# A change to a kernel

A Trainium2 kernel in raw Bass. Each change is traced through the code before it is run; then its result is given, and at the end why.

## The inputs

The reference program's inputs, by name, type and shape:

~~~text
x: float32 [1, 128, 256]
ctx_768: float32 [1, 12544, 192]
L0_xattn_Wq: float32 [256, 256]
L0_xattn_bq: float32 [256]
L0_xattn_Wk: float32 [192, 256]
L0_xattn_bk: float32 [256]
L0_xattn_Wv: float32 [192, 256]
L0_xattn_bv: float32 [256]
L0_xattn_W1: float32 [256, 512]
L0_xattn_b1: float32 [512]
L0_xattn_W2: float32 [512, 256]
L0_xattn_b2: float32 [256]
L0_attn_c_attn_w: float32 [256, 768]
L0_attn_c_attn_b: float32 [768]
L0_attn_c_proj_w: float32 [256, 256]
L0_attn_c_proj_b: float32 [256]
L0_ffn_Wg: float32 [256, 8]
L0_ffn_bg: float32 [8]
L0_ffn_W1: float32 [8, 256, 1024]
L0_ffn_b1: float32 [8, 1024]
L0_ffn_W2: float32 [8, 1024, 256]
L0_ffn_b2: float32 [8, 256]
L1_xattn_Wq: float32 [256, 1024]
L1_xattn_Wk: float32 [192, 1024]
L1_xattn_Wv: float32 [192, 1024]
L1_xattn_Wo: float32 [1024, 256]
L1_xattn_bo: float32 [256]
L1_attn_W: float32 [256, 256]
L1_ffn_router_kernel_DE: float32 [256, 8]
L1_ffn_kernel_gating_EDF: float32 [8, 256, 512]
L1_ffn_kernel_up_EDF: float32 [8, 256, 512]
L1_ffn_kernel_down_EFD: float32 [8, 512, 256]
~~~

## The kernel

This version passes the check below. Parts that the changes do not touch are left out, as marked.

~~~python
from contextlib import ExitStack
import numpy as np
import concourse.bass as bass
from concourse import mybir
F32 = mybir.dt.float32
F16 = mybir.dt.float16
ALU = mybir.AluOpType
ACT = mybir.ActivationFunctionType
AX = mybir.AxisListType
P = 128
EPS = 1e-5
H = 16
VS = 32.0
EXP_SHIFT = 8 * 0.6931471805599453
VS16 = float(np.array([VS, VS], np.float16).view(np.float32)[0])
class Settle:
    def __init__(self, engine, sem):
        self.engine, self.sem, self.n = engine, sem, 0
    def __call__(self, ins):
        self.n += 1
        ins.then_inc(self.sem, 1)
        self.engine.wait_ge(self.sem, self.n)
def bc(ap, axis, shape):
    return ap.unsqueeze(axis).to_broadcast(shape)
def by_rows(region, a, n):
    return region[:, 0:a * n].rearrange("p (a n) -> p a n", a=a)
def perceiver_kernel(nc, d, out):
    _, N_TOK, D = d["x"].shape
    _, M, C = d["ctx_768"].shape
    NE = d["L0_ffn_Wg"].shape[1]
# ... lines 31 to 33 left out
    NT = M // P
    CH = 7
    NCH = NT // CH
    assert NT % CH == 0
    CW = CH * C
    MAXC = 448
    MAXB = 2
    CLEN = CH * P
    assert CLEN == MAXB * MAXC
    CB = C - P
    NF, NF1 = F0 // P, F1 // P
    with ExitStack() as ctx:
        def sb(name, shape, dt):
            return ctx.enter_context(nc.sbuf_tensor(name, shape, dt))
        def sem(name):
            return ctx.enter_context(nc.semaphore(name))
# ... lines 50 to 68 left out
        W = sb("W", [P, 15680], F32)
# ... lines 70 to 83 left out
        ps = ctx.enter_context(nc.psum_tensor("ps", [P, 8, 512], F32))
        col_in = att[:, 0:P]
        bk_scaled = small[:, 234:236]
        def dram(name, shape, dt=F16):
            return nc.dram_tensor(name, shape, dt, kind="Internal").ap()
# ... lines 89 to 96 left out
        POOL_SPLITS = 4
        COLS_IN, TAIL_IN, GATE_IN = 6 * 16, 14 * 16, 16 * 16
        PROJ_IN = (3 * 16, 6 * 16)
        WV_IN = (2 * 16, 4 * 16)
        REST_IN = (3 * 16, 4 * 16)
        def exp0_in(e):
            return 32 * (e // 3 + 1)
        dve_own, pool_own = sem("dve_own"), sem("pool_own")
        constants, rows_blank, keys_const = sem("constants"), sem("rows_blank"), sem("keys_const")
        col_blank, ident16_made, cols_turned, cols_made = (
            sem(n) for n in ("col_blank", "ident16_made", "cols_turned", "cols_made"))
        ctx_hi_cast, ctx_split = sem("ctx_hi_cast"), sem("ctx_split")
        ab_turned, lo_turned = sem("ab_turned"), sem("lo_turned")
        hi_out, b_out, lo_out = (sem(n) for n in ("hi_out", "b_out", "lo_out"))
        ln_var, ln_rstd, ln_xn, ln_turned, ln_made = (
            sem(n) for n in ("ln_var", "ln_rstd", "ln_xn", "ln_turned", "ln_made"))
        q_projected, q_hi, q_low, q_placed = (sem(n) for n in ("q_projected", "q_hi", "q_low", "q_placed"))
        wk_scaled, wk_made, wv_made = sem("wk_scaled"), sem("wk_made"), sem("wv_made")
        max_scored, max_reduced, max_copied, max_merged, maxima_made, shift_made, shift_turned, rows_made = (
            sem(n) for n in ("max_scored", "max_reduced", "max_copied", "max_merged", "maxima_made", "shift_made",
                             "shift_turned", "rows_made"))
        keys_summed, keys_hi, keys_low = (sem(n) for n in ("keys_summed", "keys_hi", "keys_low"))
        values_summed, values_hi, values_made = (sem(n) for n in ("values_summed", "values_hi", "values_made"))
        values0_summed, values0_out = sem("values0_summed"), sem("values0_out")
        scored, exped, low_made, weighed, att_made = (
            sem(n) for n in ("scored", "exped", "low_made", "weighed", "att_made"))
        outT_made, outT_turned = sem("outT_made"), sem("outT_turned")
        tail_blank = sem("tail_blank")
        step_pe, step_act, step_dve = sem("step_pe"), sem("step_act"), sem("step_dve")
        gate_in, gate_exped, gate_made, gate_pr = (sem(n) for n in ("gate_in", "gate_exped", "gate_made", "gate_pr"))
        x_made = sem("x_made")
        hid_summed, hid_made, hid_act, exp_summed, exp_added = (
            sem(n) for n in ("hid_summed", "hid_made", "hid_act", "exp_summed", "exp_added"))
        CL, row = {}, 0
        for name, n in (("L0_xattn_bq", 2), ("L0_xattn_bk", 2), ("L0_xattn_bv", 2), ("L0_xattn_b1", 4),
                        ("L0_attn_c_attn_b", 4), ("L0_ffn_b1", NE * F0 // P)):
            CL[name] = row
            row += n
        BR = {name: n for n, name in enumerate(("L0_xattn_b2", "L0_attn_c_attn_b", "L0_attn_c_proj_b",
                                                "L1_xattn_bo", "L0_ffn_bg"))}
        def col(name, i):
            return cols[:, CL[name] + i:CL[name] + i + 1]
        def row_select(name):
            return ident[0:8, BR[name]:BR[name] + 1].to_broadcast([8, P])
        class XA:
            pass
        L0, L1 = XA(), XA()
        L0.n, L0.dh, L0.hp, L0.inner = 0, 16, 8, 256
        L0.wq, L0.wk, L0.wv = W[:, 0:512], W[:, 512:1024], W[:, 1024:1536]
        L0.wk16 = wv16[:, :, 256:512]
# ... lines 147 to 149 left out
        L0.dram = dram("keys0_hi", (256, M)), dram("keys0_low", (256, M))
        L0.every, L0.shift_rows = 8, slice(96, 128)
        L1.n, L1.dh, L1.hp, L1.inner = 1, 64, 2, 1024
        L1.wq, L1.wk = W[:, 0:2048], W[:, 2048:4096]
        L1.wv, L1.wo = stage[:, 0:2048], stage[:, 2048:4096]
        L1.wk16 = spare.rearrange("p (a n) -> p a n", a=4)
        L1.running = W[:, 7168:14336].bitcast(F16).rearrange("p (h k) -> p h k", h=H)
        L1.k_parts = ([p16_flat[:, n * CLEN:(n + 1) * CLEN] for n in range(4)]
                      + [W[:, 14784 + 448 * n:14784 + 448 * (n + 1)].bitcast(F16) for n in range(2)])
        L1.copied = [r.bitcast(F16) for r in (att[:, 0:448], att[:, 448:896], W[:, 14336:14784])]
        L1.dram = dram("keys1_hi", (1024, M)), dram("keys1_low", (1024, M))
        L1.every, L1.shift_rows = 4, slice(64, 96)
        for L in (L0, L1):
            L.nI = L.inner // P
            L.nB = NCH * L.nI
        L0.k0, L1.k0 = 0, L0.nB
        L0.gw, L1.gw = 256, 512
        L1.vw, L1.per_bank = 2 * L1.dh + 2, 3
        QUERIES = (1, 2)
        W1_OFF, W2_OFF, CA_OFF = 7616, 8640, 9664
        def wview(off, a, b):
            return W[:, off:off + a * b].rearrange("p (a b) -> p a b", a=a)
        def v_tile(n):
            w = 8 * L1.vw
            return v16[:, n % 2 * w:(n % 2 + 1) * w].rearrange("p (h c) -> p h c", h=8)
# ... lines 175 to 180 left out
        def turns_of(L):
            turns = [("ab", 0, 0), ("lo", 0, 0)] if L is L0 else []
            turns.append(("keys", 0, 0))
            for b in range(L.nB):
# ... lines 185 to 195 left out
        TURNS = (turns_of(L0), turns_of(L1))
        def is_direct(L, c, h):
            return (h + c) % L.every == 1
        N_RED, N_COP, N_MRG, PREV = {}, {}, {}, {}
        for L in (L0, L1):
            for c in range(NCH):
                for h in range(H):
                    begun = any((L.n, k, h) in N_COP for k in range(c))
                    if is_direct(L, c, h):
                        N_RED[L.n, c, h] = len(N_RED) + 1
                    else:
                        N_COP[L.n, c, h] = len(N_COP) + 1
                        if begun:
                            N_MRG[L.n, c, h] = len(N_MRG) + 1
                            PREV[L.n, c, h] = max(k for k in range(c) if (L.n, k, h) in N_COP)
        def n_max(L, c, h):
            return (L.n * NCH + c) * H + h + 1
        def k_part(L, b, part):
            return L.k_parts[2 * ((L.k0 + b) % 3) + part]
        def part_stores(L, c):
            last = L.k0 + (c + 1) * L.nI - 1
            return [16 * ((last - n) // 3 + 1) for n in range(3)]
# ... lines 218 to 222 left out
                return [(hi_out, n + 1), (b_out, n + 1)]
            if kind == "lo":
                return [(lo_out, n + 1)]
            if kind == "keys":
                return [(keys_low, L.k0 + n + 1)]
            if kind == "values":
                return [(values0_out, 2 * n + h + 1)]
            if is_direct(L, n, h):
                return [(max_reduced, N_RED[L.n, n, h])]
            return [(max_copied, N_COP[L.n, n, h])]
        KW0 = [r.bitcast(F16).rearrange("p (s k) -> p s k", s=8) for r in (stage[:, 0:3584], W[:, 1536:5120])]
        p_whole = [p16_flat.bitcast(F32), W[:, 5568:7616]]
        VW0 = L0.dh + 1
        VT0, VROW = H * VW0, CH * H * VW0 + 16
        VPARTS = ((0, 4), (4, CH))
        v_out = spare.bitcast(F32)
        v_in = [W[:, 11200 + n * VROW:11200 + (n + 1) * VROW] for n in range(2)]
        values_dram = dram("values0", (NCH, P, VROW), F32)
        O0_BANK, T0_BANK = 6, 7
        KW1 = [[W[:, o:o + 3584].bitcast(F16).rearrange("p (h k) -> p h k", h=8) for o in (7168 * n, 7168 * n + 3584)]
               for n in range(2)]
        V1_BANK, O1_BANK = 4, 5
        def n_scored1(g, t, j):
            return 2 * NT + (g * NT + t) * 2 + j + 1
        def out_cols(h):
            o = (h % L1.per_bank) * L1.vw
            return ps[:, O1_BANK + h // L1.per_bank, o:o + L1.vw]
        def p_split(part, b, j):
            o = (2 * part + b) * 1024 + j * 512
            return p16_flat[:, o:o + 512]
        EXPERT0 = (stage[:, 0:4096], W[:, 11200:15296], W[:, 0:4096])
        halves = [t[:, n * (M // 2):(n + 1) * (M // 2)].bitcast(F32) for n in range(2) for t in (ctxT_a_hi, ctxT_a_lo, ctxT_b)]
        EXPERT1 = [r[:, 0:3072] for r in halves] + [W[:, 0:3072], W[:, 3072:6144]]
        wa, wr = by_rows(W[:, 14336:14848], 2, D), by_rows(W[:, 14848:14864], 2, NE)
        sa_attT = scratch[:, 0:2 * P].rearrange("p (a q) -> p a q", a=2)
        ff_hT = scratch[:, 256:256 + 4 * P].rearrange("p (a q) -> p a q", a=4)
        qkT = scratch[:, 0:512].rearrange("p (a q) -> p a q", a=4)
        v_tok = scratch[:, 512:768]
        sa_spread = scratch[:, 768:768 + 2048].rearrange("p (h q) -> p h q", h=H)
        sa_probT = scratch[:, 768:768 + 2048].rearrange("p (h q) -> p h q", h=H)
        sa_prob = scratch[:, 2816:2816 + 2048].rearrange("p (h q) -> p h q", h=H)
        wT = scratch[0:8, 4480:4480 + P]
        hT2 = [scratch[:, 1024 * n:1024 * (n + 1)].rearrange("p (f q) -> p f q", f=NF) for n in range(2)]
# ... lines 266 to 274 left out
        D_AT, D_HID, D_SPREAD, D_CENTRED, D_PT, D_ATT, D_VCEN, D_VROWS = range(1, 9)
        def sync(sp):
            def load_blocks(s, region, src):
                a, n = src.shape[0] // P, src.shape[1]
                sp.dma_start(by_rows(region, a, n), src.rearrange("(a p) n -> p a n", p=P)).then_inc(s, 16)
            def load_split(s, region, src):
                n = src.shape[1]
                sp.dma_start(region[:, 0:n], src[0:P, :]).then_inc(s, 16)
                sp.dma_start(region[0:CB, n:2 * n], src[P:C, :]).then_inc(s, 16)
            ctx_dram = d["ctx_768"][0].rearrange("(p t) c -> p (t c)", p=P)
            def load_chunk(c):
                if c >= 3:
                    sp.wait_ge(ctx_hi_cast, c - 2)
                    sp.wait_ge(ctx_split, c - 2)
                sp.dma_start(ctx32[c % 3], ctx_dram[:, c * CW:(c + 1) * CW]).then_inc(ld_ctx[c % 3], 16)
            def store_keys(L, b):
                c, i = b // L.nI, b % L.nI
                n = L.k0 + b
                rows, ks = slice(i * P, (i + 1) * P), slice(c * CLEN, (c + 1) * CLEN)
                sp.wait_ge(keys_hi, n + 1)
                sp.dma_start(L.dram[0][rows, ks], k_part(L, b, 0)).then_inc(st_hi[n % 3], 16)
                sp.wait_ge(keys_low, n + 1)
                sp.dma_start(L.dram[1][rows, ks], k_part(L, b, 1)).then_inc(st_low[n % 3], 16)
            def wait_stores(L, c):
                for n, value in enumerate(part_stores(L, c)):
                    sp.wait_ge(st_hi[n], value)
                    sp.wait_ge(st_low[n], value)
            def load_keys0(c):
                wait_stores(L0, c)
                if c >= 2:
                    sp.wait_ge(scored, 2 * (c - 1) * CH)
                for r, part in enumerate((0, 1, 0)):
                    src = L0.dram[part][:, c * CLEN:(c + 1) * CLEN].rearrange("(s p) k -> p s k", p=32)
                    sp.dma_start(KW0[c % 2][32 * r:32 * (r + 1), :, :], src).then_inc(ld_keys[c % 2], 16)
            def store_values(c):
                for u, (a, b) in enumerate(VPARTS):
                    own = slice(a * VT0, b * VT0 if u == 0 else VROW)
                    sp.wait_ge(values0_out, 2 * c + u + 1)
                    sp.dma_start(values_dram[c, :, own], v_out[:, own]).then_inc(st_val[u], 16)
            def load_values0(c):
                for u in range(2):
                    sp.wait_ge(st_val[u], 16 * (c + 1))
                if c >= 2:
                    sp.wait_ge(weighed, (c - 1) * CH)
                sp.dma_start(v_in[c % 2], values_dram[c]).then_inc(ld_val[c % 2], 16)
            def load_keys1(n):
                g, c = n // NCH, n % NCH
                wait_stores(L1, c)
                if n >= 2:
                    sp.wait_ge(scored, n_scored1((n - 2) // NCH, ((n - 2) % NCH + 1) * CH - 1, 1))
                both, hi = KW1[n % 2]
                ks, rows = slice(c * CLEN, (c + 1) * CLEN), slice(g * 512, (g + 1) * 512)
                for dst, part in ((both[0:64, :, :], 0), (both[64:P, :, :], 1), (hi[0:64, :, :], 0)):
                    src = L1.dram[part][rows, ks].rearrange("(h p) k -> p h k", p=64)
                    sp.dma_start(dst, src).then_inc(ld_keys[n % 2], 16)
# ... lines 330 to 371 left out
            def load_expert0(e):
                region = EXPERT0[e % 3]
                load_blocks(ld_exp[e % 3], region[:, 0:2048], d["L0_ffn_W1"][e])
                load_blocks(ld_exp[e % 3], region[:, 2048:4096], d["L0_ffn_W2"][e])
            for c in range(2, NCH):
                load_keys0(c)
                load_values0(c)
            sp.wait_ge(scored, 2 * NT)
            load_expert0(0)
            load_expert0(2)
            sp.wait_ge(weighed, NT)
            load_expert0(1)
            for e in range(1, NE + 1):
# ... lines 385 to 395 left out
            def load_expert1(e):
                region = EXPERT1[e]
                load_blocks(ld_exp1[e], region[:, 0:1024], d["L1_ffn_kernel_gating_EDF"][e])
                load_blocks(ld_exp1[e], region[:, 1024:2048], d["L1_ffn_kernel_up_EDF"][e])
                load_blocks(ld_exp1[e], region[:, 2048:3072], d["L1_ffn_kernel_down_EFD"][e])
# ... lines 401 to 413 left out
            for n in range(2, 2 * NCH):
                load_keys1(n)
                if n == NCH + NCH // 2 + 2:
                    sp.wait_ge(values_summed, NT + NT // 2)
                    for e in range(3):
                        load_expert1(e)
            sp.wait_ge(scored, n_scored1(1, (NCH - 1) * CH - 1, 1))
            for e in (6, 7):
                load_expert1(e)
            sp.wait_ge(values_summed, 2 * NT)
            for e in (3, 4, 5):
                load_expert1(e)
# ... lines 426 to 430 left out
            def rsqrt_var(k):
                rstd = small[:, 8:9]
                pool.wait_ge(ln_var, k + 1)
                pool.tensor_tensor(rstd, rstd, minus_half[:, :], ALU.pow).then_inc(ln_rstd, 1)
            def split_weights16(w, dst, n):
                top, rest = w[:, 0:n], w[0:CB, n:2 * n]
                settle(pool.tensor_scalar(top, top, VS, None, ALU.mult))
                settle(pool.tensor_copy(dst[:, 0, :], top))
                settle(pool.tensor_tensor(dst[:, 1, :], top, dst[:, 0, :], ALU.subtract))
                settle(pool.tensor_scalar(rest, rest, VS, None, ALU.mult))
                settle(pool.tensor_copy(dst[0:CB, 2, :], rest))
                settle(pool.tensor_tensor(dst[0:CB, 3, :], rest, dst[0:CB, 2, :], ALU.subtract))
                return pool.tensor_copy(dst[CB:P, 2, :], rest)
# ... lines 444 to 537 left out
        def tensor(pe):
            def mm(out_, lhsT, rhs, start, stop, **kw):
                return pe.matmul(out_, lhsT, rhs, start=start, stop=stop, **kw)
            def turn_xn(k, bank):
                pe.wait_ge(ln_xn, k + 1)
                pe.transpose(ps[:, bank, 0:P], xn[:, 0:P], ident[:, :])
                pe.transpose(ps[:, bank, P:2 * P], xn[:, P:2 * P], ident[:, :]).then_inc(ln_turned, 1)
            def project_q(L):
                wq = by_rows(L.wq, 2, L.inner)
                pe.wait_ge(ld_w, PROJ_IN[L.n])
                pe.wait_ge(ln_made, 1 if L is L0 else 4)
                for i in range(L.nI):
                    o = ps[:, 7, i * P:(i + 1) * P] if L is L0 else ps[:, 6 + i // 4, i % 4 * P:(i % 4 + 1) * P]
                    for a in range(2):
                        ins = mm(o, wq[:, a, i * P:(i + 1) * P], xnT[:, a, :], a == 0, a == 1)
                    if L is L0 or i == L.nI - 1:
                        ins.then_inc(q_projected, 1)
            def turn_ab(c, slot):
                c16 = ctx16[c % 4]
                hi, b = (ps[:, 2 * slot + n, :].bitcast(F16) for n in range(2))
                pe.wait_ge(ctx_split, c + 1)
                for t in range(CH):
                    pe.transpose(hi[:, t * P:(t + 1) * P], c16[:, t, 0:P], ident16[:, :])
                for t in range(CH):
                    s = slice(t * P, (t + 1) * P)
                    pe.transpose(b[0:CB, s], c16[:, t, P:C], ident16[:, :])
                    ins = pe.transpose(b[CB:P, s], c16[:, t, C + P:2 * C], ident16[:, :])
                ins.then_inc(ab_turned, 1)
            def turn_lo(c, slot):
                lo = ps[:, 2 * slot, :].bitcast(F16)
                for t in range(CH):
                    ins = pe.transpose(lo[:, t * P:(t + 1) * P], ctx16[c % 4][:, t, C:C + P], ident16[:, :])
                ins.then_inc(lo_turned, 1)
# ... lines 571 to 587 left out
            def score_maxima(L, c, h, slot):
                b = c * L.nI + h // L.hp
                pe.wait_ge(keys_hi, L.k0 + b + 1)
                hs = slice(h * P, (h + 1) * P)
                for n in range(MAXB):
                    ins = mm(ps[:, 2 * slot + n, 0:MAXC], q_max[:, hs],
                             k_part(L, b, 0)[:, n * MAXC:(n + 1) * MAXC], True, True)
                ins.then_inc(max_scored, 1)
            def value_products(o, ks, vs):
                mm(o, ctxT_a_hi[:, ks], wv16[:, 0, vs], True, False)
                mm(o, ctxT_a_hi[:, ks], wv16[:, 1, vs], False, False)
                mm(o, ctxT_a_lo[:, ks], wv16[:, 0, vs], False, False)
                mm(o, ctxT_b[:, ks], wv16[:, 2, vs], False, False)
                return mm(o, ctxT_b[:, ks], wv16[:, 3, vs], False, True)
            def values0(c, u, slot):
                pe.wait_ge(wv_made, 1)
                a, b = VPARTS[u]
                for t in range(a, b):
                    k = c * CH + t
                    ins = value_products(ps[:, 2 * slot + (t - a) // 2, (t - a) % 2 * L0.gw:((t - a) % 2 + 1) * L0.gw],
                                         slice(k * P, (k + 1) * P), slice(0, L0.gw))
                ins.then_inc(values0_summed, 1)
            def first_pass(L):
                for i, (kind, n, h) in enumerate(TURNS[L.n]):
                    for left in turn_left(L, i - 4):
                        pe.wait_ge(*left)
                    if i == 3:
                        pe.wait_ge(q_low, 4) if L is L1 else pe.wait_ge(q_hi, 2)
                    if kind == "ab":
                        turn_ab(n, i % 4)
# ... lines 618 to 624 left out
                    elif kind == "values":
                        values0(n, h, i % 4)
                    else:
                        if n == 0:
                            pe.wait_ge(q_hi, h // L.hp + 1 if L is L0 else 4)
                        score_maxima(L, n, h, i % 4)
                pe.wait_ge(shift_made, L.n + 1)
                bank = O0_BANK if L is L0 else O1_BANK
                mm(ps[L.shift_rows, bank, 0:P], shift_pair, ident[:, :], True, True).then_inc(shift_turned, 1)
            def score0(t, j):
                n, c = 2 * t + j, t // CH
                bank = n % 3 * 2
                if n >= 3:
                    pe.wait_ge(exped, n - 2)
                if t % CH == 0 and j == 0:
                    pe.wait_ge(ld_keys[c % 2], 48 * (c // 2 + 1))
                own = slice(t % CH * P, (t % CH + 1) * P)
                for i in range(4):
                    s = 4 * j + i
                    ins = mm(ps[:, bank + i // 2, i % 2 * 256:(i % 2 + 1) * 256], KW0[c % 2][:, s, own],
                             q_one[:, s * 256:(s + 1) * 256], True, True)
                ins.then_inc(scored, 1)
            def weigh0(t):
                c = t // CH
                pe.wait_ge(exped, 2 * t + 2)
                if t % CH == 0:
                    pe.wait_ge(ld_val[c % 2], 16 * (c // 2 + 1))
                for k in range(4):
                    for i in range(4):
                        h = 4 * k + i
                        v0 = t % CH * VT0 + h * VW0
                        ins = mm(ps[32 * i:32 * (i + 1), O0_BANK, k * P:(k + 1) * P], v_in[c % 2][:, v0:v0 + 32],
                                 p_whole[t % 2][:, h * P:(h + 1) * P], t == 0 and k == 0, t == NT - 1,
                                 skip_group_check=True)
                ins.then_inc(weighed, 1)
            def attend0():
                first_pass(L0)
                pe.wait_ge(keys_const, 1)
                pe.wait_ge(q_placed, 1)
                pe.wait_ge(rows_made, 1)
                for t in range(NT + 1):
                    if t < NT:
                        for j in range(2):
                            score0(t, j)
                    if t:
                        weigh0(t - 1)
                pe.wait_ge(outT_made, 1)
                for k in range(4):
                    ins = pe.transpose(ps[:, T0_BANK, k * P:(k + 1) * P], att[:, 512 + k * P:512 + (k + 1) * P],
                                       ident[:, :])
                ins.then_inc(outT_turned, 1)
            def score1(g, t, j):
                i, n = (g * NT + t) * 2 + j, g * NCH + t // CH
                bank = i % 4
                if i >= 4:
                    pe.wait_ge(low_made, i - 3)
                if t % CH == 0 and j == 0:
                    pe.wait_ge(ld_keys[n % 2], 48 * (NCH // 2) + 48 * (n // 2 + 1))
                own = slice(t % CH * P, (t % CH + 1) * P)
                both, hi = KW1[n % 2]
                for k in range(4):
                    hh = 4 * j + k
                    qs = slice((8 * g + hh) * P, (8 * g + hh + 1) * P)
                    o = ps[:, bank, k * P:(k + 1) * P]
                    mm(o, both[:, hh, own], q_one[:, qs], True, False)
                    ins = mm(o, hi[:, hh, own], q_two[:, qs], False, True)
                ins.then_inc(scored, 1)
            def weigh1(g, t):
                i, b = g * NT + t, t % 2
                pe.wait_ge(exped, n_scored1(g, t, 1))
                pe.wait_ge(values_made, i + 1)
                pe.wait_ge(low_made, 2 * i + 2)
                if t == 0 and g:
                    pe.wait_ge(att_made, 2)
                v4 = v_tile(i)
                kw = dict(skip_group_check=True)
                for h in range(8):
                    o = out_cols(h)
                    hh = slice(h % 4 * P, (h % 4 + 1) * P)
                    mm(o, p_split(0, b, h // 4)[:, hh], v4[:, h, :], t == 0 and h % L1.per_bank == 0, False, **kw)
                    ins = mm(o[:, 0:L1.dh + 2], p_split(1, b, h // 4)[:, hh], v4[:, h, 0:L1.dh + 2], False,
                             t == NT - 1, **kw)
                ins.then_inc(weighed, 1)
            def attend1():
                first_pass(L1)
                pe.wait_ge(wv_made, 2)
                pe.wait_ge(keys_const, 3)
                for g in range(2):
                    for t in range(NT + 1):
                        if t < NT:
                            if g or t:
                                pe.wait_ge(values_made, g * NT + t)
                            value_products(ps[:, V1_BANK, 0:L1.gw], slice(t * P, (t + 1) * P),
                                           slice(g * L1.gw, (g + 1) * L1.gw)).then_inc(values_summed, 1)
                            if g == 0 and t == 0:
                                pe.wait_ge(q_placed, 2)
                                pe.wait_ge(rows_made, 2)
                            for j in range(2):
                                score1(g, t, j)
                        if t:
                            weigh1(g, t - 1)
            pe.wait_ge(constants, 1)
            pe.wait_ge(ld_bias, COLS_IN)
            pe.transpose(ps[:, 7, 0:P], col_in, ident[:, :]).then_inc(cols_turned, 1)
            pe.wait_ge(cols_made, 1)
            pe.wait_ge(ident16_made, 1)
            attend0()
            pe.wait_ge(att_made, 1)
            pe.wait_ge(ld_bias, TAIL_IN)
            pe.wait_ge(ld_w2, REST_IN[0])
            for i in range(2):
                ins = pe.transpose(ps[:, 0, i * P:(i + 1) * P], att[:, i * P:(i + 1) * P], ident[:, :])
            ins.then_inc(step_pe, 1)
            pe.wait_ge(step_dve, D_AT)
# ... lines 739 to 804 left out
            def down0(e):
                b = e % 2
                w2 = by_rows(EXPERT0[e % 3][:, 2048:4096], NF, D)
                pe.wait_ge(hid_made, 2 * (e + 1))
                if e >= 2:
                    pe.wait_ge(exp_added, e - 1)
                for f in range(NF):
                    ins = mm(ps[:, 6 + b, 0:D], hT2[b][:, f, :], w2[:, f, :], f == 0, f == NF - 1)
                ins.then_inc(exp_summed, 1)
# ... lines 814 to 851 left out
            def hidden1(e):
                b = e % 2
                region = EXPERT1[e]
                pe.wait_ge(ld_exp1[e], 48)
                if e >= 2:
                    pe.wait_ge(hid_made, 2 * NE + e - 1)
                for o, w in ((ps[:, 2 + 2 * b, :], by_rows(region[:, 0:1024], 2, F1)),
                             (ps[:, 3 + 2 * b, :], by_rows(region[:, 1024:2048], 2, F1))):
                    for f in range(NF1):
                        for a in range(2):
                            ins = mm(o[:, f * P:(f + 1) * P], w[:, a, f * P:(f + 1) * P], xnT[:, a, :], a == 0, a == 1)
                    ins.then_inc(hid_summed, 1)
            def down1(e):
                b = e % 2
                wdn = by_rows(EXPERT1[e][:, 2048:3072], NF1, D)
                pe.wait_ge(hid_made, 2 * NE + e + 1)
                if e >= 2:
                    pe.wait_ge(exp_added, NE + e - 1)
                for f in range(NF1):
                    ins = mm(ps[:, 6 + b, 0:D], fuse[b][:, f, :], wdn[:, f, :], f == 0, f == NF1 - 1)
                ins.then_inc(exp_summed, 1)
# ... lines 873 to 877 left out
        def scalar(act):
            def exp(out_, in_, scale=1.0):
                return act.activation(out_, in_, ACT.Exp, scale=scale)
            def copy_xnT(k, bank):
                act.wait_ge(ln_turned, k + 1)
                act.copy(xnT[:, :, :], ps[:, bank, 0:2 * P].rearrange("p (a b) -> p a b", a=2)).then_inc(ln_made, 1)
            def cast_chunk(c):
                act.wait_ge(ld_ctx[c % 3], 16 * (c // 3 + 1))
                if c >= 4:
                    act.wait_ge(lo_turned, c - 3)
                act.copy(ctx16[c % 4][:, :, 0:C],
                         ctx32[c % 3].rearrange("p (t c) -> p t c", t=CH)).then_inc(ctx_hi_cast, 1)
            def keys_out(L, b, slot):
# ... lines 891 to 897 left out
                if L is L0:
                    i = b % L.nI
                    ins = act.activation(dst, src, ACT.Identity, bias=bk_scaled[:, i:i + 1])
                else:
                    ins = act.copy(dst, src)
                ins.then_inc(keys_hi, 1)
            def copy_maxima(L, c, h, slot):
                src = ps[:, 2 * slot:2 * slot + 2, 0:MAXC]
                act.wait_ge(max_scored, n_max(L, c, h))
                if m := N_MRG.get((L.n, c, h)):
                    if m > 3:
                        act.wait_ge(max_merged, m - 3)
                    dst = L.copied[m % 3]
                else:
                    dst = L.running[:, h, :]
                act.copy(dst.rearrange("p (n k) -> p n k", n=MAXB), src).then_inc(max_copied, 1)
            def first_pass(L):
                for i, (kind, n, h) in enumerate(TURNS[L.n]):
                    if kind == "ab":
                        if n + 2 < NCH:
                            cast_chunk(n + 2)
                        act.wait_ge(ab_turned, n + 1)
                        act.copy(ctxT_a_hi[:, n * CLEN:(n + 1) * CLEN],
                                 ps[:, i % 4 * 2, :].bitcast(F16)[:, 0:CLEN]).then_inc(hi_out, 1)
                    elif kind == "keys":
                        keys_out(L, n, i % 4)
                    elif kind == "max" and not is_direct(L, n, h):
                        copy_maxima(L, n, h, i % 4)
            def attend0():
                first_pass(L0)
                for t in range(NT):
                    for j in range(2):
                        n = 2 * t + j
                        act.wait_ge(scored, n + 1)
                        if t >= 2:
                            act.wait_ge(weighed, t - 1)
                        exp(p_whole[t % 2][:, j * 1024:(j + 1) * 1024].rearrange("p (b k) -> p b k", b=2),
                            ps[:, n % 3 * 2:n % 3 * 2 + 2, :], 1.0 / VS).then_inc(exped, 1)
            def attend1():
                first_pass(L1)
                for n, value in enumerate(part_stores(L1, NCH - 1)):
                    act.wait_ge(st_hi[n], value)
                    act.wait_ge(st_low[n], value)
                for g in range(2):
                    for t in range(NT):
                        i = g * NT + t
                        for j in range(2):
                            bank = (2 * i + j) % 4
                            act.wait_ge(scored, n_scored1(g, t, j))
                            if i >= 2:
                                act.wait_ge(weighed, NT + i - 1)
                            exp(p_split(0, t % 2, j), ps[:, bank, :], 1.0 / VS)
                            exp(ps[:, bank, :], ps[:, bank, :], 1.0 / VS).then_inc(exped, 1)
            def copy_attT(n, dst, bank, value):
                nb = -(-n // 4)
                w = min(n, 4) * P
                act.wait_ge(step_pe, value)
                return act.copy(dst.rearrange("p (b i) q -> p b (i q)", b=nb), ps[:, bank:bank + nb, 0:w])
            def gate(k, second):
                act.wait_ge(gate_pr, 1 if k == 0 else 2)
                exp(g_pr, g_pr).then_inc(gate_exped, 1)
                if second:
                    act.wait_ge(gate_pr, 3)
                    exp(g_pr, g_pr).then_inc(gate_exped, 1)
            act.wait_ge(cols_turned, 1)
            act.copy(cols[:, :], ps[:, 7, 0:P]).then_inc(cols_made, 1)
            cast_chunk(0)
            cast_chunk(1)
            copy_xnT(0, 6)
            attend0()
            copy_xnT(1, 0)
            act.wait_ge(step_pe, PE_V)
            act.copy(v_tok, ps[:, 2, 0:D]).then_inc(step_act, 1)
            act.wait_ge(step_dve, D_CENTRED)
            exp(sa_prob, sa_prob).then_inc(step_act, 1)
            act.wait_ge(step_pe, PE_PT)
            act.copy(sa_probT[:, 0:8, :].rearrange("p (b j) q -> p b (j q)", b=2), ps[:, 0:2, :]).then_inc(step_act, 1)
            copy_attT(2, sa_attT, 5, PE_AT2).then_inc(step_act, 1)
            copy_xnT(2, 0)
            gate(0, False)
            act.wait_ge(step_pe, PE_WT)
            act.copy(wT, ps[0:8, 2, 0:P]).then_inc(step_act, 1)
            def gelu0(e):
                b = e % 2
                for k in range(NF // 4):
                    act.wait_ge(hid_summed, 2 * e + k + 1)
                    if e >= 2:
                        act.wait_ge(exp_summed, e - 1)
                    for j in range(4):
                        f = 4 * k + j
                        ins = act.activation(hT2[b][:, f, :], ps[:, 2 + 2 * b + k, j * P:(j + 1) * P],
                                             ACT.Gelu_apprx_tanh, bias=col("L0_ffn_b1", e * NF + f))
                    ins.then_inc(hid_made, 1)
# ... lines 991 to 994 left out
            wk_b = L1.wk[0:CB, 1024:2048]
            act.activation(L1.wk16[:, 0, :], L1.wk[:, 0:1024], ACT.Copy, scale=VS)
            act.activation(L1.wk16[0:CB, 2, :], wk_b, ACT.Copy, scale=VS)
            act.activation(L1.wk16[CB:P, 2, :], wk_b, ACT.Copy, scale=VS).then_inc(wk_scaled, 1)
            copy_xnT(3, 6)
            act.wait_ge(q_projected, 3)
# ... lines 1001 to 1003 left out
            for j in range(2):
                rows = slice(64 * j, 64 * (j + 1))
                act.activation(by_head[rows, :, :, j, :], q4[rows], ACT.Copy, scale=0.125).then_inc(q_hi, 1)
            attend1()
            copy_attT(8, attT1, 1, PE_AT3).then_inc(step_act, 1)
            copy_xnT(4, 0)
            act.wait_ge(step_dve, D_VCEN)
            exp(prob, prob).then_inc(step_act, 1)
            act.wait_ge(step_pe, PE_VT)
            act.copy(probT, ps[:, 2, 0:P])
            act.copy(va_rows, ps[0:1, 2, P:4 * P]).then_inc(step_act, 1)
            copy_xnT(5, 0)
            gate(1, True)
# ... lines 1017 to 1022 left out
        def vector(dve):
            settle = Settle(dve, dve_own)
            def ts(out_, a, s1, s2, op0, op1=None):
                if op1 is None:
                    return dve.tensor_scalar(out_, a, s1, None, op0)
                return dve.tensor_scalar(out_, a, s1, s2, op0, op1)
            def tt(out_, a, b, op):
                return dve.tensor_tensor(out_, a, b, op)
            def layernorm(k):
                stats, mv, rstd = small[:, 0:6], small[:, 6:8], small[:, 8:9]
                settle(dve.bn_stats(stats, x[:, :]))
                settle(dve.bn_aggr(mv, stats))
                ts(rstd, mv[:, 1:2], EPS, None, ALU.add).then_inc(ln_var, 1)
                dve.wait_ge(ln_rstd, k + 1)
                ts(xn[:, :], x[:, :], mv[:, 0:1], rstd, ALU.subtract, ALU.mult).then_inc(ln_xn, 1)
            def residual(bank, value, n):
                dve.wait_ge(step_pe, value)
                tt(x[:, :], ps[:, bank, 0:D], x[:, :], ALU.add).then_inc(x_made, 1)
                dve.wait_ge(x_made, n)
            def split_chunk(c):
                whole = ctx32[c % 3].rearrange("p (t c) -> p t c", t=CH)
                dve.wait_ge(ld_ctx[c % 3], 16 * (c // 3 + 1))
                dve.wait_ge(ctx_hi_cast, c + 1)
                tt(ctx16[c % 4][:, :, C:2 * C], whole, ctx16[c % 4][:, :, 0:C], ALU.subtract).then_inc(ctx_split, 1)
            def keys_low_out(L, b, slot):
                n = L.k0 + b
# ... lines 1049 to 1053 left out
                if L is L0:
                    i = b % L.nI
                    ins = dve.scalar_tensor_tensor(out=low, in0=src, scalar=bk_scaled[:, i:i + 1], in1=hi,
                                                   op0=ALU.add, op1=ALU.subtract)
                else:
                    ins = tt(low, src, hi, ALU.subtract)
                ins.then_inc(keys_low, 1)
            def merge(L, c, h):
                m = N_MRG[L.n, c, h]
                dve.wait_ge(max_copied, N_COP[L.n, c, h])
                if before := N_MRG.get((L.n, PREV[L.n, c, h], h)):
                    dve.wait_ge(max_merged, before)
                tt(L.running[:, h, :], L.running[:, h, :], L.copied[m % 3], ALU.max).then_inc(max_merged, 1)
            def first_pass(L):
                turns = TURNS[L.n]
                settle(dve.memset(mpart, -3e38))
                for i in range(len(turns) + 2):
                    kind, n, h = turns[i] if i < len(turns) else ("end", 0, 0)
                    if kind == "ab":
                        if n + 2 < POOL_SPLITS:
# ... lines 1074 to 1097 left out
                for _ in range(4):
                    w //= 2
                    settle(tt(L.running[:, :, 0:w], L.running[:, :, 0:w], L.running[:, :, w:2 * w], ALU.max))
                dve.tensor_reduce(mpart[:, :, 4], L.running[:, :, 0:w], AX.X, ALU.max).then_inc(maxima_made, 1)
                dve.wait_ge(maxima_made, L.n + 1)
                settle(dve.tensor_reduce(mx_all, mpart, AX.X, ALU.max))
                settle(ts(mx_all, mx_all, -1.0 / VS, EXP_SHIFT, ALU.mult, ALU.add))
                settle(dve.tensor_copy(shift_hi, mx_all))
                dve.tensor_copy(shift_pair[:, 0:H], shift_hi)
                tt(shift_pair[:, H:2 * H], mx_all, shift_hi, ALU.subtract).then_inc(shift_made, 1)
                rows, bank = L.shift_rows, O0_BANK if L is L0 else O1_BANK
                dve.wait_ge(shift_turned, L.n + 1)
                dve.wait_ge(rows_blank, 2 * L.n + 1)
                tt((q_one if L is L0 else q_two)[rows, :].rearrange("p (h q) -> p h q", h=H),
                   bc(ps[rows, bank, 0:P], 1, [32, H, P]), bc(by16[rows, :], 2, [32, H, P]), ALU.mult).then_inc(rows_made, 1)
            def place_q0():
                dve.wait_ge(q_projected, 2)
                for g in range(2):
                    settle(ts(qT[:, g, :], ps[:, 7, g * P:(g + 1) * P], col("L0_xattn_bq", g), 0.25, ALU.add, ALU.mult))
                    settle(dve.tensor_copy(q_part[:, g, :], qT[:, g, :]))
                    tt(q_rest[:, g, :], qT[:, g, :], q_part[:, g, :], ALU.subtract)
                    tt(q_max[:, g * 1024:(g + 1) * 1024].rearrange("p (h q) -> p h q", h=8),
                       bc(q_part[:, g, :], 1, [P, 8, P]), bc(head16[:, :], 2, [P, 8, P]), ALU.mult).then_inc(q_hi, 1)
            def values0_copy(c, u, slot):
                a, b = VPARTS[u]
                src = ps[:, 2 * slot:2 * slot + 2, :].rearrange("p b (h c) -> p (b h) c", c=L0.dh)
                dst = v_out[:, a * VT0:b * VT0].rearrange("p (h c) -> p h c", c=VW0)
                dve.wait_ge(values0_summed, 2 * c + u + 1)
                if c:
                    dve.wait_ge(st_val[u], 16 * c)
                dve.tensor_copy(dst[:, :, 0:L0.dh], src[:, 0:(b - a) * H, :]).then_inc(values0_out, 1)
            def split_values1(i):
                v4 = v_tile(i)
                vp = ps[:, V1_BANK, 0:L1.gw].rearrange("p (h c) -> p h c", h=8)
                dve.wait_ge(values_summed, i + 1)
                if i >= 2:
                    dve.wait_ge(weighed, NT + i - 1)
                dve.tensor_copy(v4[:, :, 0:L1.dh], vp).then_inc(values_hi, 1)
                dve.wait_ge(values_hi, i + 1)
                tt(v4[:, :, L1.dh + 2:L1.vw], vp, v4[:, :, 0:L1.dh], ALU.subtract).then_inc(values_made, 1)
            def normalise0():
                dve.wait_ge(weighed, NT)
                dve.tensor_copy(att[:, 512:1024], ps[:, O0_BANK, :]).then_inc(outT_made, 1)
                dve.wait_ge(outT_turned, 1)
                o = ps[:, T0_BANK, :].rearrange("p (h c) -> p h c", h=H)
                inv = small[:, 16:32]
                settle(ts(inv, o[:, :, L0.dh], VS, None, ALU.mult))
                settle(dve.reciprocal(inv, inv))
                tt(att[:, 0:D].rearrange("p (h c) -> p h c", h=H), o[:, :, 0:L0.dh], bc(inv, 2, [P, H, L0.dh]),
                   ALU.mult).then_inc(att_made, 1)
            def normalise1(g):
                dh, vw, gw, per = L1.dh, L1.vw, L1.gw, L1.per_bank
                inv = small[:, 224:232]
                dve.wait_ge(weighed, NT + (g + 1) * NT)
                for h0 in range(0, 8, per):
                    nh = min(per, 8 - h0)
                    o = ps[:, O1_BANK + h0 // per, 0:nh * vw].rearrange("p (h c) -> p h c", h=nh)
                    a = att[:, g * gw + h0 * dh:g * gw + (h0 + nh) * dh].rearrange("p (h c) -> p h c", h=nh)
                    i = inv[:, h0:h0 + nh]
                    ts(i, o[:, :, dh], VS, None, ALU.mult)
                    settle(dve.tensor_copy(a, o[:, :, 0:dh]))
                    dve.reciprocal(i, i)
                    settle(tt(a, o[:, :, dh + 2:vw], a, ALU.add))
                    ins = tt(a, a, bc(i, 2, [P, nh, dh]), ALU.mult)
                ins.then_inc(att_made, 1)
                dve.wait_ge(att_made, g + 2)
            def attend0():
                first_pass(L0)
                dve.memset(bias_rows, 0.0).then_inc(tail_blank, 1)
                normalise0()
            def attend1():
                first_pass(L1)
                for g in range(2):
                    for t in range(NT):
                        i = g * NT + t
                        split_values1(i)
                        for j in range(2):
                            dve.wait_ge(exped, n_scored1(g, t, j))
                            tt(p_split(1, t % 2, j), ps[:, (2 * i + j) % 4, :], p_split(0, t % 2, j),
                               ALU.subtract).then_inc(low_made, 1)
                    normalise1(g)
            def gate(k, bank, second):
                mxe, tot, rank = small[:, 256:257], small[:, 257:258], small[:, 264:272]
                grid, eq = small[:, 272:336], small[:, 336:400]
                g3, q3 = (t.rearrange("p (e j) -> p e j", e=NE) for t in (grid, eq))
                logits = ps[:, bank, 0:NE]
                dve.wait_ge(gate_in, k + 1)
                settle(dve.tensor_reduce(mxe, logits, AX.X, ALU.max))
                ts(g_pr, logits, mxe, None, ALU.subtract).then_inc(gate_pr, 1)
                dve.wait_ge(gate_exped, k + 1)
                settle(dve.tensor_reduce(tot, g_pr, AX.X, ALU.add))
                settle(dve.reciprocal(tot, tot))
                settle(ts(g_pr, g_pr, tot, None, ALU.mult))
                pj, pe_ = bc(g_pr, 1, [P, NE, NE]), bc(g_pr, 2, [P, NE, NE])
                tt(g3, pj, pe_, ALU.is_gt)
                settle(tt(q3, pj, pe_, ALU.is_equal))
                settle(tt(q3, q3, lower[:, :, :], ALU.mult))
                settle(tt(g3, g3, q3, ALU.add))
                settle(dve.tensor_reduce(rank, g3, AX.X, ALU.add))
                last = ts(rank, rank, 1.5, None, ALU.is_lt)
                if second:
                    settle(dve.tensor_reduce(mxe, g_pr, AX.X, ALU.max))
                    ts(g_pr, g_pr, mxe, None, ALU.subtract).then_inc(gate_pr, 1)
                    dve.wait_ge(gate_exped, 3)
                else:
                    settle(last)
                settle(tt(g_w, g_pr, rank, ALU.mult))
                settle(dve.tensor_reduce(tot, g_w, AX.X, ALU.add))
                if not second:
                    settle(ts(tot, tot, 1e-6, None, ALU.add))
                settle(dve.reciprocal(tot, tot))
                ts(g_w, g_w, tot, None, ALU.mult).then_inc(gate_made, 1)
                dve.wait_ge(gate_made, k + 1)
            def add_expert(e, first):
                b = e % 2
                dve.wait_ge(exp_summed, first + e + 1)
                dve.scalar_tensor_tensor(out=x[:, :], in0=ps[:, 6 + b, 0:D], scalar=g_w[:, e:e + 1], in1=x[:, :],
                                         op0=ALU.mult, op1=ALU.add).then_inc(exp_added, 1)
                dve.wait_ge(exp_added, first + e + 1)
# ... lines 1217 to 1236 left out
            for n in range(4):
                ins = ts(qkT[:, n, :], ps[:, 1, n * P:(n + 1) * P], col("L0_attn_c_attn_b", n),
                         0.25 if n < 2 else 1.0, ALU.add, ALU.mult)
            settle(ins)
            for i in range(2):
                ins = tt(sa_spread[:, 8 * i:8 * i + 8, :], bc(qkT[:, i, :], 1, [P, 8, P]),
                         bc(head16[:, :], 2, [P, 8, P]), ALU.mult)
            ins.then_inc(step_dve, 1)
# ... lines 1245 to 1248 left out
            settle(dve.tensor_reduce(mx4, sch, AX.X, ALU.max))
            tt(sa_prob.rearrange("p (b j) q -> p b j q", b=4), sch, bc(mx4, 3, [P, 4, 4, P]),
               ALU.subtract).then_inc(step_dve, 1)
            dve.wait_ge(step_act, A_EXP)
# ... lines 1253 to 1257 left out
            dve.wait_ge(step_pe, PE_AV)
            tt(att[:, 0:D].rearrange("p (h d) -> p h d", h=H), ps[:, 4, 0:D].rearrange("p (h d) -> p h d", h=H),
               bc(tot, 2, [P, H, 16]), ALU.mult).then_inc(step_dve, 1)
            residual(6, PE_PR, 2)
# ... lines 1262 to 1307 left out
            for e in range(NE):
# ... lines 1309 to 1311 left out
                if e >= 2:
                    dve.wait_ge(exp_summed, NE + e - 1)
                tt(fuse[b].rearrange("p f q -> p (f q)"), ps[:, 3 + 2 * b, :], sig[b], ALU.mult).then_inc(hid_made, 1)
                if e:
                    add_expert(e - 1, NE)
# ... lines 1317 to 1323 left out
_OUTS = [((1, 128, 256), "float32")]
def kernel(**inputs):
# ... lines 1326 to 1331 left out
    for name in inputs:
        a = _np.ascontiguousarray(inputs[name])
        arrays[f"in_{name}_dram"] = a
        args[name] = nc.dram_tensor(f"in_{name}_dram", a.shape, _mybir.dt.from_np(a.dtype), kind="ExternalInput").ap()
    shape, dtype = _OUTS[0]
    out = nc.dram_tensor("out_0_dram", shape, _mybir.dt.from_np(_np.dtype(dtype)), kind="ExternalOutput").ap()
# ... lines 1338 to 1341 left out
~~~

## The check

Each version is built for the chip and then run in the instruction-level simulator with its race detector on. The run must end, and the outputs must be finite and agree with the reference within bounds. A version can fail by a data race, a semaphore race, a deadlock, NaN or inf, wrong values, a read of memory that it has not written, or a refusal by the build. The simulator fills memory that was never written with NaN and refuses most reads of bytes that still belong to an earlier tile.

## Change 1, to the kernel above

~~~diff
--- before.py
+++ after.py
@@ -241,7 +241,11 @@
         O0_BANK, T0_BANK = 6, 7
         KW1 = [[W[:, o:o + 3584].bitcast(F16).rearrange("p (h k) -> p h k", h=8) for o in (7168 * n, 7168 * n + 3584)]
                for n in range(2)]
-        V1_BANK, O1_BANK = 4, 5
+        O1_BANK = 5
+        def s_bank(i):
+            return ps[:, i % 3, :]
+        def v_bank(i):
+            return ps[:, 3 + i % 2, 0:L1.gw]
         def n_scored1(g, t, j):
             return 2 * NT + (g * NT + t) * 2 + j + 1
         def out_cols(h):
@@ -675,9 +679,8 @@
                 ins.then_inc(outT_turned, 1)
             def score1(g, t, j):
                 i, n = (g * NT + t) * 2 + j, g * NCH + t // CH
-                bank = i % 4
-                if i >= 4:
-                    pe.wait_ge(low_made, i - 3)
+                if i >= 3:
+                    pe.wait_ge(low_made, i - 2)
                 if t % CH == 0 and j == 0:
                     pe.wait_ge(ld_keys[n % 2], 48 * (NCH // 2) + 48 * (n // 2 + 1))
                 own = slice(t % CH * P, (t % CH + 1) * P)
@@ -685,7 +688,7 @@
                 for k in range(4):
                     hh = 4 * j + k
                     qs = slice((8 * g + hh) * P, (8 * g + hh + 1) * P)
-                    o = ps[:, bank, k * P:(k + 1) * P]
+                    o = s_bank(i)[:, k * P:(k + 1) * P]
                     mm(o, both[:, hh, own], q_one[:, qs], True, False)
                     ins = mm(o, hi[:, hh, own], q_two[:, qs], False, True)
                 ins.then_inc(scored, 1)
@@ -712,9 +715,10 @@
                 for g in range(2):
                     for t in range(NT + 1):
                         if t < NT:
-                            if g or t:
-                                pe.wait_ge(values_made, g * NT + t)
-                            value_products(ps[:, V1_BANK, 0:L1.gw], slice(t * P, (t + 1) * P),
+                            i = g * NT + t
+                            if i >= 2:
+                                pe.wait_ge(values_made, i - 1)
+                            value_products(v_bank(i), slice(t * P, (t + 1) * P),
                                            slice(g * L1.gw, (g + 1) * L1.gw)).then_inc(values_summed, 1)
                             if g == 0 and t == 0:
                                 pe.wait_ge(q_placed, 2)
@@ -941,13 +945,19 @@
                 for g in range(2):
                     for t in range(NT):
                         i = g * NT + t
+                        if i % 2:
+                            act.wait_ge(values_summed, i + 1)
+                            if i >= 2:
+                                act.wait_ge(weighed, NT + i - 1)
+                            act.copy(v_tile(i)[:, :, 0:L1.dh],
+                                     v_bank(i).rearrange("p (h c) -> p h c", h=8)).then_inc(values_hi, 1)
                         for j in range(2):
-                            bank = (2 * i + j) % 4
+                            bank = s_bank(2 * i + j)
                             act.wait_ge(scored, n_scored1(g, t, j))
                             if i >= 2:
                                 act.wait_ge(weighed, NT + i - 1)
-                            exp(p_split(0, t % 2, j), ps[:, bank, :], 1.0 / VS)
-                            exp(ps[:, bank, :], ps[:, bank, :], 1.0 / VS).then_inc(exped, 1)
+                            exp(p_split(0, t % 2, j), bank, 1.0 / VS)
+                            exp(bank, bank, 1.0 / VS).then_inc(exped, 1)
             def copy_attT(n, dst, bank, value):
                 nb = -(-n // 4)
                 w = min(n, 4) * P
@@ -1128,11 +1138,12 @@
                 dve.tensor_copy(dst[:, :, 0:L0.dh], src[:, 0:(b - a) * H, :]).then_inc(values0_out, 1)
             def split_values1(i):
                 v4 = v_tile(i)
-                vp = ps[:, V1_BANK, 0:L1.gw].rearrange("p (h c) -> p h c", h=8)
-                dve.wait_ge(values_summed, i + 1)
-                if i >= 2:
-                    dve.wait_ge(weighed, NT + i - 1)
-                dve.tensor_copy(v4[:, :, 0:L1.dh], vp).then_inc(values_hi, 1)
+                vp = v_bank(i).rearrange("p (h c) -> p h c", h=8)
+                if i % 2 == 0:
+                    dve.wait_ge(values_summed, i + 1)
+                    if i >= 2:
+                        dve.wait_ge(weighed, NT + i - 1)
+                    dve.tensor_copy(v4[:, :, 0:L1.dh], vp).then_inc(values_hi, 1)
                 dve.wait_ge(values_hi, i + 1)
                 tt(v4[:, :, L1.dh + 2:L1.vw], vp, v4[:, :, 0:L1.dh], ALU.subtract).then_inc(values_made, 1)
             def normalise0():
@@ -1173,7 +1184,7 @@
                         split_values1(i)
                         for j in range(2):
                             dve.wait_ge(exped, n_scored1(g, t, j))
-                            tt(p_split(1, t % 2, j), ps[:, (2 * i + j) % 4, :], p_split(0, t % 2, j),
+                            tt(p_split(1, t % 2, j), s_bank(2 * i + j), p_split(0, t % 2, j),
                                ALU.subtract).then_inc(low_made, 1)
                     normalise1(g)
             def gate(k, bank, second):
~~~

### Trace

1. The hunks, in the diff's order.
 - Constants: `V1_BANK` goes. `s_bank(i)` is bank i % 3 and `v_bank(i)` is bank 3 + i % 2; `O1_BANK` stays 5.
 - `score1`: it waits `low_made >= i - 2` from i = 3 and writes `s_bank(i)`.
 - PE `attend1`: the wait becomes `values_made >= i - 1` from i = 2, and the output is `v_bank(i)`.
 - ACT `attend1`: for odd i a copy of `v_bank(i)` into `v_tile(i)` raises `values_hi`; the exps use `s_bank`.
 - DVE `split_values1`: copy and increment only for even i; the wait `values_hi >= i + 1` stays for all i.
 - DVE `attend1`: the low subtraction reads `s_bank(2 * i + j)`.

2. Banks. Scores take 0, 1, 2, values 3 and 4, and `out_cols` takes 5 + h // 3, which is 5, 6, 7 for h = 0..7. A value tile has `gw` = 512 fp32, which is 2048 bytes, one full bank. The three groups are disjoint.

3. Does `s_bank` get overwritten before its last reader? For i = 3, PE writes bank 0 after `low_made >= 1`, the subtraction of score 0. That subtraction follows `exped`, raised by the second exp, and the Trainium skill's PSUM page says that ScalarE and VectorE queues are strict FIFO; it is the last reader. For i = 4 the wait is 2, bank 1. In the last tile the general wait i - 2 names score i - 3, the previous occupant. This closes.

4. Does `v_bank` get overwritten early? Tile 2 writes bank 3 after `values_made >= 1`, raised by the subtraction of tile 0. Tile 3 waits for 2, which covers tile 1. The wait i - 1 always covers tile i - 2, and `values_made` has one incrementing engine. The subtraction of an odd tile also follows the ACT copy through `values_hi`. This rests on the count of `values_hi`, examined in step 7.

5. Are banks 3 and 4 free when the first value products start? PE `first_pass(L1)` ends with `pe.wait_ge(shift_made, L.n + 1)`. DVE raises that after `maxima_made`, behind its merges, which wait `max_copied`. Parts of that pass are left out, but the last turns' copies and direct reductions feed the maxima, so the turn banks have been read by then as far as the printed lines show.

6. Can the shorter score ring or the moved copy deadlock? At tile t PE issues the value product t, scores 2t and 2t + 1, then `weigh1(t - 1)`. Score 2t + 1 waits `low_made >= 2t - 1`, the first subtraction of tile t - 1. That needs an exp of tile t - 1, which waits `weighed >= NT + t - 2`, reached by `weigh1(t - 3)`, issued earlier. The ACT copy for odd tile t - 1 waits for product t - 1 and the same weigh count, also earlier. DVE subtraction t - 1 then has its copy. At the turn of groups, `normalise1(0)` needs only `weighed` 2 * NT, from the `t == NT` trip, and afterwards `att_made` reaches 2 for `weigh1(1, 0)`. No cycle.

7. Can `values_hi >= i + 1` be met by an increment other than the one meant? The semaphore now has two producers: DVE for i = 0, 2, 4 and ACT for i = 1, 3, 5.
 - Tile 0: DVE issues `dve.tensor_copy(v4[:, :, 0:L1.dh], vp).then_inc(values_hi, 1)`, then waits `values_hi >= 1`.
 - Tile 1 on ACT: for i = 0 ACT waits only for `scored` 2 * NT + 1 and 2 * NT + 2, as `i >= 2` is false. For i = 1 it waits `values_summed >= 2`, then copies and raises `values_hi`. Its `weighed` wait is skipped as well.
 - Tile 1 on PE: the wait on `values_made` starts at i = 2, so product 1 follows product 0 and scores 0 and 1 without any wait on DVE's split of tile 0. The `rows_made >= 2` wait names a DVE instruction that precedes the copy of tile 0.
 So nothing orders ACT's copy of tile 1 after DVE's copy of tile 0. The count 1 can come from ACT while DVE's own copy is unfinished.

8. Is the first pair only a start-up case? Tile 2: DVE waits `weighed >= NT + 1`, copies, and waits `values_hi >= 3`. ACT's copy of tile 3 waits `values_summed >= 4` and `weighed >= NT + 2`. PE product 3 waits `values_made >= 2`, tile 1's subtraction, and `weigh1(0, 1)` needs `values_made >= 2` and `low_made >= 4`. None of those needs the tile 2 copy. Copies 0, 1 and 3 can make the count 3 while copy 2 is in flight. The same holds for each even tile whose odd successor exists.

9. Does the odd wait suffer too? For i = 1 the wait is 2, which needs copies 0 and 1. DVE has already passed its own wait for tile 0, and ACT's copy of tile 3 needs `weighed >= NT + 2`, which follows `values_made >= 2`. So the odd waits are sound once the even ones are; the even ones are at fault.

10. What does a wrongly met wait let through? DVE's subtraction reads `v4[:, :, 0:L1.dh]`, just written by the preceding DVE copy. The VectorE page warns that the drain does not make a same-engine read after write safe without a semaphore. The semaphore that stood for it no longer proves the copy, so a stale read is possible on hardware.

11. Is the ACT copy itself legal? It reads fp32 PSUM and writes the tile in `v16`, which ScalarE may do. Its write waits `weighed >= NT + i - 1`, which covers tile i - 2, the previous user of that half. This closes.

12. Weighing. Banks, ring waits and progress hold. The fault met first is the shared count on `values_hi`: two engines raise it without order, and the wait of tile 0 can be met by either. The missing order is in the program's structure, independent of timing, so a race detector should report it at that wait. The stale read of step 10 is the consequence and ranks behind it. The forecast is a semaphore race.

Verdict before the run: it fails with a semaphore race (chance of passing: 6 in 100).

### Result

The version failed with a semaphore race.

~~~text
SemaphoreRace: Activation (I-20131) increments semaphore 172:values_hi from 1 to 2 and is not ordered after DVE (I-23924)'s wait for it >= 1, which can be met by DVE (I-23922) (incremented it to 1) and also by this update: on hardware the wait may pass after either.
~~~

## Trying a fix

Step 7 found it: on `values_hi`, DVE I-23922 is tile 0's copy, I-23924 its wait for 1, and Activation I-20131 tile 1's unordered copy. Each engine's copies need a separate count. `settle` can prove every even copy through `dve_own`, leaving `values_hi` to ACT.

~~~diff
--- before.py
+++ after.py
@@ -1144,6 +1144,7 @@
                     if i >= 2:
                         dve.wait_ge(weighed, NT + i - 1)
-                    dve.tensor_copy(v4[:, :, 0:L1.dh], vp).then_inc(values_hi, 1)
-                dve.wait_ge(values_hi, i + 1)
+                    settle(dve.tensor_copy(v4[:, :, 0:L1.dh], vp))
+                else:
+                    dve.wait_ge(values_hi, (i + 1) // 2)
                 tt(v4[:, :, L1.dh + 2:L1.vw], vp, v4[:, :, 0:L1.dh], ALU.subtract).then_inc(values_made, 1)
             def normalise0():
~~~

Even tiles wait on DVE's own copy; odd tiles 1, 3, 5 wait for `values_hi` 1, 2, 3, raised only by ACT in that order. No semaphore is added and the split of the copies stays. For odd tiles DVE inherits the product and weighing order through ACT. The main remaining risk is a hazard hidden in left-out lines, such as earlier users of `v16` that ACT's copy of tile 1 does not await, so a pass is likely but not sure. Chance of passing: 88 in 100.

The patched version passed the check.

The run confirms that separate counts clear the race and that no further fault shows in the simulator; the patched version was not run on a chip. The patch cures the fault: even tiles wait through `dve_own`, odd tiles through `values_hi`, raised now by ACT alone. It adds no order beyond waits DVE already had, and gives up neither the split of the copies nor the bank rings. The statement before the run that each engine's copies "need a separate count" is too strict: a shared count would also be sound if each ACT copy were ordered after DVE's preceding copy or after DVE's wait for it. The one edit mends all tiles, and the forecast's worry about `v16` in left-out lines did not come true in this run.

## Why change 1 failed

The deciding rule is this: for a wait for at least a count, an increment that the wait did not count is safe if it is ordered after the wait, or after the increments that the wait counted. ACT's copy of tile 1 is ordered after neither.

In the original kernel DVE alone raised `values_hi`, and each wait followed its own increment.

A chip can be harmed: if ACT's increment came first, the subtraction could read DVE's copy unfinished, as step 10 says. The failing version was not run on a chip.

The trace in hindsight. Step 7 decided it: "nothing orders ACT's copy of tile 1 after DVE's copy of tile 0".

Recounted and holding: score wait i - 2, product wait i - 1, `weighed` NT + 2 for tile 3, and `low_made` 4 for `weigh1(0, 1)`. Step 8's later pairs follow from the code, but the message reports only the first. Step 4 leans only on the odd tiles' waits, which step 9 finds sound; the count fails at the even tiles' waits. Step 5 rested partly on left-out turn lines. The patched version's pass agrees with the bank reuse and progress of steps 3 to 6, for the simulator only.

To carry over. When two engines raise one semaphore, check for each wait that every increment it does not count is ordered after the wait, or after the increments that it counts.
